# A change to a kernel

A Trainium2 kernel in raw Bass. Each change is traced through the code before it is run; then its result is given, and at the end why.

## The inputs

From the reference program:

~~~python
kernel_name = 'mk_xattn_ffn_d2_seqx_r8_2553f0'
~~~

The reference program's inputs, by name, type and shape:

~~~text
x: float32 [16, 64, 256]
ctx_512: float32 [16, 64, 64]
L0_ffn_router_w: float32 [8, 256]
L0_ffn_gate_w: float32 [8, 512, 256]
L0_ffn_up_w: float32 [8, 512, 256]
L0_ffn_down_w: float32 [8, 256, 512]
L1_xattn_Wq: float32 [2048, 256]
L1_xattn_w_kc_q: float32 [16, 128, 192]
L1_xattn_w_kc_kv: float32 [16, 128, 64]
L1_xattn_W_qr: float32 [16, 192, 64]
L1_xattn_W_kr: float32 [16, 64, 64]
L1_xattn_Wo: float32 [256, 2048]
L1_ffn_weight: float32 [256, 256]
L1_ffn_scale: float32 [256]
L1_ffn_expert_masks: float32 [32, 256, 256]
L1_ffn_router_w: float32 [32, 256]
~~~

## The kernel

This version passes the check below. Parts that the changes do not touch are left out, as marked.

~~~python
from contextlib import ExitStack
import numpy as np
import concourse.bass as bass
from concourse import mybir
F32, F32R, BF16, I32, U32 = mybir.dt.float32, mybir.dt.float32r, mybir.dt.bfloat16, mybir.dt.int32, mybir.dt.uint32
ALU, ACT, AX = mybir.AluOpType, mybir.ActivationFunctionType, mybir.AxisListType
P = 128
NT = 8
H = 256
S = 64
NPAIR = 16
NKV = 8
HD = 8
KVW = 2 * 2 * 4 * S
KV_TILE = KVW + 2 * NKV * 2 * (HD + 1)
EPS = 1e-5
MAGIC = 1.5 * 2.0 ** 23
NE = 8
FF = 512
NBLK = 24
XROW = 258
# ... lines 22 to 31 left out
NU = NH // 2
KD = 128
QD = 192
# ... lines 35 to 40 stand in the diff
C_W = C_QCOS + 3 * 2 * S
Q_SCALE = float(np.float32(1.0) / np.sqrt(np.float32(HD)))
class Chain:
    def __init__(self, eng, sem):
        self.eng, self.sem, self.base, self.n = eng, sem, 0, 0
    def __call__(self, ins):
        self.n += 1
        ins.then_inc(self.sem, 1)
# ... lines 49 to 55 left out
class Routing:
    def __init__(self, sb, s, n_e, n_blk, choices):
        n = choices * NT
        self.n_e, self.n_blk, self.choices = n_e, n_blk, choices
        self.logits = sb(f"logits{s}", [P, NT, n_e])
        self.top = sb(f"top{s}", [P, NT, 8])
        self.top_i = sb(f"top_i{s}", [P, NT, 8], U32)
# ... lines 63 to 66 left out
        self.counts = sb(f"counts{s}", [P, 3, n_e])
        self.counts_i = sb(f"counts_i{s}", [P, 2, n_e], I32)
# ... lines 69 to 75 stand in the diff
def build(nc, x, ctx_in, cst_in, sel_in, kv_in, router_w, ffn_w, fold_in, rot_in,
          weight_t, scale, masks_t, router_dt, out):
    with ExitStack() as ctx:
        places = {}
        place = [SBUF_BASE]
        def sb(name, shape, dt=F32):
            n = int(np.prod(shape[1:])) * (2 if dt == BF16 else 4)
            at = place[0]
            place[0] = (at + n + 31) // 32 * 32
            places[name] = at
            return nc.alloc_sbuf_tensor_at(name, shape, dt, offset=at)
        def over(name, base, shape, dt):
            return nc.alloc_sbuf_tensor_at(name, shape, dt, offset=places[base])
        def sem(name):
            return ctx.enter_context(nc.semaphore(name))
        bank = [ctx.enter_context(nc.psum_tensor(f"bank{i}", [P, 512], F32)) for i in range(8)]
        X = sb("X", [P, NT, H])
        ctx_sb = sb("ctx_sb", [P, 3 * NT, S])
        ctxn, ctx2 = ctx_sb[:, 0:NT], ctx_sb[:, NT:]
        cst = sb("cst", [P, C_W])
        ident = sb("ident", [P, P], BF16)
        stats = sb("stats", [P, NT, 6])
        mv = sb("mv", [P, NT, 2])
        var = sb("var", [P, NT])
        half_bits = sb("half_bits", [P, NT], I32)
        rstd = sb("rstd", [P, NT])
        root_tmp = sb("root_tmp", [P, 2, NT])
        identf = sb("identf", [P, P])
        ones = sb("ones", [P, P])
        ones_b = sb("ones_b", [P, P], BF16)
        before = sb("before", [P, P], BF16)
        before_e = sb("before_e", [NE_D, NE_D])
# ... lines 108 to 113 stand in the diff
        kvr2 = sb("kvr2", [P, 2 * NT, S])
        kvrT = sb("kvrT", [P, NT * P])
# ... lines 116 to 122 left out
        W = sb("W", [P, NE, 3, 4 * H], BF16)
        r_raw = sb("r_raw", [NE, H])
        rT = sb("rT", [P, 2, NE])
        RB = Routing(sb, "_b", NE, NBLK, 2)
        below = sb("below", [P, NBLK, NE])
        block_e = sb("block_e", [P, NBLK])
        block_ei = sb("block_ei", [P, NBLK], U32)
        below2 = sb("below2", [P, NBLK, NE])
# ... lines 131 to 136 stand in the diff
        kv = sb("kv", [P, NT, KV_TILE])
        negsel = sb("negsel", [96, 4, 512], BF16)
# ... lines 139 to 154 left out
        xg = [sb(f"xg{i}", [P, XROW], BF16) for i in range(4)]
# ... lines 156 to 161 left out
        yg = sb("yg", [P, NT, 2, H])
        assert place[0] <= SBUF_END - 2 * 4 * NT * H
        place[0] = SBUF_END - 2 * 4 * NT * H
        XN = sb("XN", [P, NT, H])
# ... lines 166 to 168 left out
        f_rot = [sb(f"f_rot{i}", [S, R_W]) for i in range(2)]
        def fold_part(i, lo, n):
            return f_all[i][:, lo:lo + 2 * n].rearrange("p (h n) -> p h n", h=2)
        f_wq, f_kcq, f_wo, f_kv = ([fold_part(i, lo, n) for i in range(2)] for lo, n in ((0, H), (2 * H, QD), (2 * H + 2 * QD, H), (4 * H + 2 * QD, S)))
        VW = sb("VW", [P, NU, H])
# ... lines 174 to 183 left out
        AW_hi = [sb(f"AW_hi{i}", [P, 2, 2 * QD], F32R) for i in range(2)]
        place[0] = places["WE"]
        AW_lo = [sb(f"AW_lo{i}", [P, 2, 2 * QD], F32R) for i in range(2)]
# ... lines 187 to 233 left out
        dgT = sb("dgT", [P, NT, 2 * P])
        pT_d += xT
# ... lines 236 to 242 stand in the diff
        sel_loaded = sem("sel_loaded")
        consts_built, bconsts_built = sem("consts_built"), sem("bconsts_built")
# ... lines 245 to 256 left out
        XN_ready, XN_turned, XNT_ready, logits_ready = sem("XN_ready"), sem("XN_turned"), sem("XNT_ready"), sem("logits_ready")
# ... lines 258 to 261 left out
        gathered = [sem(f"gathered{i}") for i in range(4)]
        xg_turned, xgT_ready, block_w_ready, gu_ready, hid_scaled = (sem(n) for n in ("xg_turned", "xgT_ready", "block_w_ready", "gu_ready", "hid_scaled"))
# ... lines 264 to 270 stand in the diff
        A_ready, A_done = (sem(n) for n in ("A_ready", "A_done"))
        V_ready, V_done, M_ready, M_done = (sem(n) for n in ("V_ready", "V_done", "M_ready", "M_done"))
        q_ready, roped_ready, keyed, qrT_ready = (sem(n) for n in ("q_ready", "roped_ready", "keyed", "qrT_ready"))
        s_ready, s_less, s_exp, prob_ready = (sem(n) for n in ("s_ready", "s_less", "s_exp", "prob_ready"))
# ... lines 275 to 290 left out
        def inverse_root(dve, link, lo=0, hi=NT):
# ... lines 292 to 298 left out
        def positions(dve, link, R, start, nth, B):
            n = R.choices * NT
            link(dve.tensor_tensor(R.base[:], R.base[:], start[:, None, :].to_broadcast([P, NT, R.n_e]), ALU.add))
            for k in range(R.choices):
                link(dve.tensor_tensor(R.picked[:], R.hot[:, k], R.base[:], ALU.mult))
                link(dve.tensor_reduce(R.pos[:, 0, k * NT:(k + 1) * NT], R.picked[:], AX.X, ALU.add))
            pos, lo, blk = (R.pos[:, i, :] for i in range(3))
            link(dve.tensor_copy(R.pos_i[:], pos))
# ... lines 307 to 313 stand in the diff
                c = slice(k * NT, (k + 1) * NT)
                dve.tensor_tensor(R.of_block[:, 1, c], R.of_block[:, 0, c],
                                  cst[:, C_TILE:C_TILE + NT, None].to_broadcast([P, NT, R.n_blk]), ALU.mult)
            dve.tensor_scalar(R.of_block[:, 2], R.of_block[:, 0], cst[:, C_ROW:C_ROW + 1], None, ALU.mult)
            dve.tensor_tensor(R.at_row[:], lo[:, :, None].to_broadcast([P, n, P]),
# ... lines 319 to 324 stand in the diff
            for back in range(NT):
                pe.matmul(B[:, back * n_e:n], (ones_b if back else before)[:], hot[:, 0:n - back * n_e],
# ... lines 327 to 331 left out
        def sort(pe, R, B, nth):
            pe.wait_ge(spots_ready, nth)
            n = R.choices * NT
            for c in range(n):
                for part in (1, 2):
# ... lines 337 to 342 stand in the diff
            link(ins)
            for t in range(NT):
                ins = dve.max_index(R.top_i[:, t, :], R.top[:, t, :], R.logits[:, t, :])
            link(ins)
        def mark(dve, link, R):
            link(dve.tensor_copy(R.top_f[:], R.top_i[:, :, 0:R.choices]))
# ... lines 349 to 352 left out
        def _(sp):
            def load_x(c):
                sp.dma_start(X[:, 2 * c:2 * c + 2, :], x.rearrange("(t p) d -> p t d", p=P)[:, 2 * c:2 * c + 2, :]).then_inc(x_loaded[c], 16)
            def load_kv(t):
                sp.dma_start(kv[:, t, :], kv_in[t]).then_inc(kv_loaded[t % 4], 16)
            def load_expert(e):
                sp.dma_start(raw[e % 3][:].rearrange("p m n -> p (m n)"), ffn_w[e]).then_inc(raw_loaded[e % 3], 16)
            load_x(0)
            load_kv(0)
            sp.dma_start(negsel[:].bitcast(F32).rearrange("p a n -> p (a n)"), sel_in).then_inc(sel_loaded, 16)
# ... lines 363 to 369 left out
            sp.dma_start(cst[:], cst_in).then_inc(cst_loaded, 16)
            sp.dma_start(ctx_sb[:].rearrange("p b d -> p (b d)"), ctx_in).then_inc(ctx_loaded, 16)
            sp.dma_start(r_raw[:], router_w).then_inc(r_loaded, 16)
            for e in range(3, NE):
                load_kv(e)
                sp.wait_ge(raw_used, e - 2)
                load_expert(e)
            def load_fold(u):
                sp.dma_start(f_all[u % 2][:], fold_in[u]).then_inc(f_loaded[u % 2], 16)
                sp.dma_start(f_rot[u % 2][:], rot_in[u]).then_inc(f_loaded[u % 2], 16)
            sp.wait_ge(raw_used, NE)
            for par in range(2):
                load_fold(par)
# ... lines 383 to 393 stand in the diff
            def load_masks(part, lo, hi):
                sp.dma_start(WE[:, lo:hi], masks_t[lo:hi].rearrange("e p n -> p e n")).then_inc(m_loaded[part], 16)
            for u in range(2, NU):
                sp.wait_ge(M_ready, u - 1)
# ... lines 398 to 400 left out
            sp.wait_ge(keyed, 2 * NU + 2)
            for n, (lo, hi) in enumerate(MASKS_LATE):
                load_masks(1 + n // 2, lo, hi)
            sp.wait_ge(sorted_stored, 16 * NT)
            sorted_rows = x_sorted.rearrange("(b p) d -> p b d", p=P)
            for g in range(4):
                sp.dma_start(dg[:, 2 * g:2 * g + 2, 0:H], sorted_rows[:, 2 * g:2 * g + 2, 0:H]).then_inc(dg_loaded[g], 16)
            for g in range(2):
                sp.dma_start(dg[:, 4 * g:4 * g + 4, H:], sorted_rows[:, 4 * g:4 * g + 4, H:]).then_inc(rest_loaded, 16)
        @block.gpsimd
        def _(pool):
# ... lines 412 to 419 left out
            pool.memset(ones_b[:], 1.0).then_inc(bconsts_built, 1)
            link(pool.memset(before[:], 0.0))
            pool.affine_select(out=before[:], in_=before[:], compare_op=ALU.is_ge, fill=1.0, base=0,
                               pattern=[[-1, P]], channel_multiplier=1).then_inc(bconsts_built, 1)
            link(pool.memset(before_e[:], 0.0))
            pool.affine_select(out=before_e[:], in_=before_e[:], compare_op=ALU.is_ge, fill=1.0, base=0,
                               pattern=[[-1, NE_D]], channel_multiplier=1).then_inc(bconsts_built, 1)
# ... lines 427 to 431 left out
            for dst, src in ((kvr2[:], ctx2), (kvr[:, :, 0, :], ctxn)):
                n = src.shape[1]
                r = rot[:, 0:n, :]
                cos = cst[:, None, C_KCOS:C_KCOS + S].to_broadcast([P, n, S])
                sin = cst[:, None, C_KSIN:C_KSIN + S].to_broadcast([P, n, S])
                link(pool.tensor_tensor(dst, src, cos, ALU.mult))
                link(pool.tensor_tensor(r[:, :, 0:32], src[:, :, 32:64], sin[:, :, 0:32], ALU.mult))
# ... lines 439 to 459 stand in the diff
                if late < 0:
# ... lines 461 to 468 left out
            for t in range(NT):
                pool.wait_ge(XN_d_ready, t + 1)
                pool.indirect_dma_start(out=x_sorted, out_offset=bass.IndirectOffsetOnAxis(ap=slot_u[:, t:t + 1], axis=0),
                                        in_=pay[:, t, :], in_offset=None).then_inc(sorted_stored, 16)
            pool.memset(acc[:], 0.0).then_inc(acc_cleared, 1)
            for b in range(NT):
                pool.wait_ge(z_final, b + 1)
                pool.indirect_dma_start(out=out, out_offset=bass.IndirectOffsetOnAxis(ap=dg[:, b, 2 * H:].bitcast(U32), axis=0),
                                        in_=dg[:, b, H:2 * H], in_offset=None).then_inc(out_stored, 16)
            pool.wait_ge(out_stored, 16 * NT)
        @block.tensor
        def _(pe):
            pe.wait_ge(consts_built, 3)
            def keys(t, kvl, bb, kvhalf):
                at = (bb * 2 + kvhalf) * 4 * S
                return kv[32 * kvl:32 * kvl + 32, t, at:at + 4 * S]
            def values(t, bb, head):
                at = KVW + (bb * NKV + head) * 2 * (HD + 1)
# ... lines 487 to 529 left out
            def weigh(t):
                if t:
                    pe.wait_ge(att_read, t)
                for r in range(2):
                    pe.wait_ge(turned_read, 4 * t + 2 * r + 2)
                    for kvhalf in range(2):
                        blk = kvhalf * 2 + r
                        for bb in range(2):
                            for j in range(4):
                                kvl, parity = 2 * r + j // 2, j % 2
                                at = (kvhalf * 2 + parity) * P + bb * S
# ... lines 541 to 554 left out
            for t in range(NT):
# ... lines 556 to 568 left out
                if t + 1 < NT:
                    turn_max(t + 1)
# ... lines 571 to 576 stand in the diff
            for k in range(2):
                mm = pe.transpose(bank[3][:, k * NE:(k + 1) * NE], r_raw[:, k * P:(k + 1) * P], identf[0:NE, 0:NE])
            mm.then_inc(r_turned, 1)
            pe.wait_ge(XN_ready, 1)
# ... lines 581 to 607 left out
            def gate_up(j, par, e):
                pe.wait_ge(xgT_ready, j + 2)
                pe.wait_ge(hid_done, j + 1)
# ... lines 611 to 621 left out
            def down(j, par, e):
                pe.wait_ge(hT_ready, j + 2)
                pe.wait_ge(y_copied, j + 1)
                for k in range(4):
# ... lines 626 to 631 stand in the diff
                    gate_up(j - 1, (j - 1) % 2, expert_of(j - 1))
            with pe.Fori(0, NBLK // 4 - 1) as i:
# ... lines 634 to 640 left out
            for j in range(NBLK - 4, NBLK):
                e_down = expert_of(j)
                turn_hidden(j, j % 2)
# ... lines 644 to 683 stand in the diff
                            mm = pe.matmul(bank[g][:], a[:, k, c * P:(c + 1) * P], b[:, k, g * 512:(g + 1) * 512],
                                           start=k == 0 and i == 0, stop=k == 1 and i == 2)
# ... lines 686 to 700 left out
                pe.wait_ge(V_done, u + 1)
# ... lines 702 to 708 left out
            def scores(u, last=False):
                pe.wait_ge(qrT_ready, 2 * u + 4)
                pe.wait_ge(A_split, 2 * u + (2 if last else 4))
                pe.sem_inc(pe_waited, 1)
# ... lines 713 to 726 left out
            def contexts(u):
                pe.wait_ge(probT_ready, 2 * u + 2)
                pe.sem_inc(pe_waited, 1)
                for n in range(2 * NT):
                    for h in range(2):
                        b = (n + NT * h) % (2 * NT)
# ... lines 733 to 750 stand in the diff
            scores(0)
            with pe.Fori(0, NU // 2 - 1) as i:
                for u, q, par in ((2 * i + 1, i + 1, 1), (2 * i + 2, i + 1, 0)):
                    rotated(u, par)
                    fold(u + 1, q, 1 - par)
# ... lines 756 to 761 left out
            pe.wait_ge(s_less, 2 * (NU - 1) + 4)
# ... lines 763 to 849 left out
        def _(act):
# ... lines 851 to 863 left out
            def over_mean(e):
                act.wait_ge(w_rec_ready, e + 1)
                act.activation(raw[e % 3][:, 0, :], raw[e % 3][:, 0, :], ACT.Identity, scale=w_rec[e % 2][:, 0:1],
                               bias=magic[:]).then_inc(w_scaled, 1)
            def magnitudes(e, m):
# ... lines 869 to 872 left out
                ins = act.activation(W[:, e, m, :], raw[e % 3][:, m, :], ACT.Abs, accum_out=w_sum[e % 2][:, m:m + 1])
                if m == 2:
                    ins.then_inc(w_summed, 1)
            def outputs(t):
# ... lines 877 to 879 left out
                act.activation(o_sb[:], bank[6][:], ACT.Copy).then_inc(pv_read, 1)
            act.wait_ge(magic_set, 1)
            act.activation(o_sb[:, 0:1], magic[:], ACT.Exp, scale=0.0).then_inc(table_loaded, 1)
# ... lines 883 to 887 left out
            for t in range(NT):
# ... lines 889 to 896 left out
                for kvl in range(1, 4):
                    if t + 1 < NT:
# ... lines 899 to 904 stand in the diff
                act.wait_ge(XN_turned, h + 1)
                act.activation(XNT[:, :, 2 * h * P:2 * (h + 1) * P], bank[4 + h % 4][:].rearrange("p (k n) -> p k n", k=2),
                               ACT.Copy).then_inc(XNT_ready, 1)
            act.wait_ge(xs_ready, 1)
            for t in range(NT):
                act.activation(xq32[:, t, :], XN[:, t, :], ACT.Identity, scale=row_max[:, 1, t:t + 1], bias=magic[:]).then_inc(xq_ready, 1)
            act.wait_ge(gap_ready, 1)
            act.activation(gate[:, 1, :], gate[:, 0, :], ACT.Exp).then_inc(gate_exp, 1)
            act.sem_inc(xgT_ready, 1)
            act.sem_inc(hT_ready, 1)
            act.sem_inc(y_copied, 1)
            def rows(j, par, r):
                act.wait_ge(xg_turned, j + 1)
                act.activation(hs[r][:, 0:1], xg[r][:, H:H + 2].bitcast(F32), ACT.Copy, scale=block_w[:, 0, bass.ds(j, 1)])
                act.activation(xgT[par][:], bank[0].bitcast(BF16)[:, 0:H], ACT.Copy).then_inc(xgT_ready, 1)
            def relus(j, par):
                act.wait_ge(gu_ready, j + 1)
                act.wait_ge(hid_done, j + 1)
                act.activation(relu[par][:], bank[1 + par][:], ACT.Relu).then_inc(relu_ready, 1)
            def hidden_scaled(j, r):
                act.wait_ge(h_scale_ready, j + 1)
                act.activation(hid[r][:], hid[r][:], ACT.Identity, scale=hs[r][:, 4:5], bias=magic[:]).then_inc(hid_scaled, 1)
            def hidden_rows(j, par):
                act.wait_ge(h_turned, j + 3)
# ... lines 929 to 935 stand in the diff
                rows(j, j % 2, j)
                if j:
# ... lines 938 to 944 stand in the diff
                    hidden_rows(j, r % 2)
                    rows(j + 4, r % 2, r)
                    relus(j + 3, (r + 1) % 2)
                    outputs(j, 2 * i + r // 2, r % 2, r)
            for j in range(NBLK - 4, NBLK):
                if j + 1 < NBLK:
                    hidden_scaled(j + 1, (j + 1) % 4)
                hidden_rows(j, j % 2)
# ... lines 953 to 969 stand in the diff
                    act.activation(prob[:, :, h, :], prob[:, :, h, :], ACT.Exp).then_inc(s_exp, 1)
            def queries(u):
                for g in range(2):
                    act.wait_ge(keyed, 2 * u + g + 3)
                    act.wait_ge(s_ready, u + 1)
                    act.activation(qrT[:, g * 512:(g + 1) * 512], bank[2 + g][:], ACT.Copy).then_inc(qrT_ready, 1)
            def probs(u):
                for g in range(2):
                    act.wait_ge(prob_turned, 2 * u + g + 1)
                    act.wait_ge(c_ready, u + 1)
                    act.activation(probT[:, g * 512:(g + 1) * 512], bank[6 + g][:], ACT.Copy).then_inc(probT_ready, 1)
            def contexts(u):
                act.wait_ge(c_ready, u + 2)
# ... lines 983 to 989 stand in the diff
                               ACT.Copy).then_inc(XNT_ready, 1)
            queries(0)
            fold(1, 1)
            exps(0)
            with act.Fori(0, NU // 2 - 1) as i:
# ... lines 995 to 1006 left out
            def copy_logits(t):
                act.wait_ge(l_ready, t + 1)
                act.activation(l_d[:, t, :], bank[6 + t % 2][:, 0:NE_D], ACT.Copy).then_inc(l_copied, 1)
# ... lines 1010 to 1017 left out
            for batch, tiles in enumerate((range(FIRST_ROWS), range(FIRST_ROWS, NT))):
# ... lines 1019 to 1023 left out
                for t in tiles:
                    act.activation(pay[:, t, 0:H], pay[:, t, H:2 * H], ACT.Identity, scale=row_scale[:, 0, t:t + 1],
                                   bias=row_scale[:, 1, t:t + 1]).then_inc(XN_d_ready, 1)
# ... lines 1027 to 1048 left out
        def _(dve):
# ... lines 1050 to 1052 left out
            def statistics(tiles):
                for t in tiles:
                    ins = dve.bn_stats(stats[:, t, :], X[:, t, :])
                link(ins)
            def aggregate():
                for t in range(NT):
                    ins = dve.bn_aggr(mv[:, t, :], stats[:, t, :])
                link(ins)
                link(dve.tensor_scalar(var[:], mv[:, :, 1], EPS, None, ALU.add))
                inverse_root(dve, link)
            def query_scale(lo, hi):
                for t in range(lo, hi):
                    ins = dve.bn_aggr(mv[:, t, :], stats[:, t, :])
# ... lines 1066 to 1106 left out
            def over_mean(e):
                dve.wait_ge(w_rec_ready, e + 1)
                for m in (1, 2):
                    ins = dve.tensor_scalar(raw[e % 3][:, m, :], raw[e % 3][:, m, :], w_rec[e % 2][:, m:m + 1], MAGIC, ALU.mult, ALU.add)
                link(ins)
            def below_one(e, m, n):
                ins = dve.tensor_scalar(W[:, e, m:m + n, :], raw[e % 3][:, m:m + n, :], MAGIC, 1.0, ALU.subtract, ALU.min)
# ... lines 1114 to 1126 left out
            for c in range(1, NT // 2):
                dve.wait_ge(x_loaded[c], 16)
                for t in (2 * c, 2 * c + 1):
                    ins = dve.bn_stats(stats[:, t, :], X[:, t, :])
# ... lines 1131 to 1154 left out
            def normalise():
                aggregate()
                for t in range(NT):
                    ins = dve.tensor_scalar(XN[:, t, :], X[:, t, :], mv[:, t, 0:1], rstd[:, t:t + 1], ALU.subtract, ALU.mult)
                ins.then_inc(XN_ready, 1)
# ... lines 1160 to 1174 left out
            dve.tensor_tensor(gate[:, 0, :], RB.top[:, :, 1], RB.top[:, :, 0], ALU.subtract).then_inc(gap_ready, 1)
            mark(dve, link, RB)
            dve.tensor_tensor(RB.hot_b[:], RB.hot[:, 0], RB.hot[:, 1], ALU.add).then_inc(hot_ready, 1)
# ... lines 1178 to 1187 left out
            link(dve.tensor_tensor_scan(upto, ones[:, 0:NE], n_blocks, 0.0, ALU.mult, ALU.add))
            link(dve.tensor_tensor(start, upto, n_blocks, ALU.subtract))
            link(dve.tensor_scalar(start, start, float(P), None, ALU.mult))
            positions(dve, link, RB, start, 1, bank[5])
            link(dve.tensor_tensor(below[:], upto[:, None, :].to_broadcast([P, NBLK, NE]),
                                   cst[:, C_IOTA:C_IOTA + NBLK, None].to_broadcast([P, NBLK, NE]), ALU.is_le))
# ... lines 1194 to 1199 stand in the diff
            link(dve.tensor_tensor(below[:], block_e[:, :, None].to_broadcast([P, NBLK, NE]),
                                   cst[:, None, C_IOTA:C_IOTA + NE].to_broadcast([P, NBLK, NE]), ALU.is_equal))
            for k in range(2):
                link(dve.tensor_tensor(below2[:], below[:], w_prod[:, k:k + 1, :].to_broadcast([P, NBLK, NE]), ALU.mult))
                link(dve.tensor_reduce(block_w[:, k, :], below2[:], AX.X, ALU.add))
            dve.sem_inc(block_w_ready, 1)
            dve.sem_inc(hid_done, 2)
            def hidden(j, r):
# ... lines 1208 to 1212 left out
                dve.tensor_tensor(hid[r][:], hid[r][:], bank[3 + par][:], ALU.mult).then_inc(hid_done, 1)
                dve.wait_ge(hid_done, j + 3)
# ... lines 1215 to 1219 left out
            def integers(j, par, r):
                dve.wait_ge(hid_scaled, j + 1)
                dve.wait_ge(h_turned, j + 1)
                dve.tensor_scalar(hid_q[par][:], hid[r][:], MAGIC, None, ALU.subtract).then_inc(hq_ready, 1)
# ... lines 1224 to 1227 left out
            with dve.Fori(1, NBLK // 4) as i:
# ... lines 1229 to 1231 left out
                    integers(4 * i + r - 1, (r - 1) % 2, (r - 1) % 4)
                link.leave(NBLK // 4 - 1, 16)
# ... lines 1234 to 1243 stand in the diff
                                  mask_m[:, None, :].to_broadcast([P, 2, 2 * P]), ALU.mult).then_inc(M_done, 1)
            def rope(u, n):
# ... lines 1246 to 1249 left out
                for r in range(2):
                    at = C_QCOS + (2 * c + r) * S
                    ins = dve.tensor_tensor(roped[n][:, r, :].rearrange("p (b s) -> p b s", s=S), src,
                                            cst[:, None, at:at + S].to_broadcast([P, 8, S]), ALU.mult)
                ins.then_inc(roped_ready, 1)
            def less_max(u, h):
                dve.wait_ge(s_ready, u + 2)
                dve.wait_ge(prob_turned, 2 * u + 0) if not isinstance(u, int) or u else None
                src = bank[4 + h][:].rearrange("p (t l) -> p t l", l=S)
                link(dve.tensor_reduce(s_stat[:, h, 0, :], src, AX.X, ALU.max))
                dve.tensor_tensor(prob[:, :, h, :], src, s_stat[:, h, 0, :, None].to_broadcast([P, NT, S]), ALU.subtract).then_inc(s_less, 1)
            def by_sum(u, h):
                dve.wait_ge(s_exp, 2 * u + h + 1)
# ... lines 1263 to 1277 stand in the diff
                                  XNT_hi[:, :, 2 * h * P:2 * (h + 1) * P].bitcast(F32), ALU.subtract).then_inc(XNT_split, 1)
            for n in range(NUNIT):
                rope(0, n)
            fold(1, 1)
            dve.wait_ge(d_loaded, 48)
            link(dve.tensor_scalar(w_raw[:], w_raw[:], 2.0, MAGIC, ALU.mult, ALU.add))
# ... lines 1284 to 1316 left out
            def scales(lo, hi):
                for t in range(lo, hi):
                    ins = dve.bn_aggr(mv[:, t, :], stats[:, t, :])
# ... lines 1320 to 1405 left out
            def pairs_d(i, last):
                packs = [blocks_of(8 // PACK * i + g) for g in range(8 // PACK)]
                for r in range(8):
# ... lines 1409 to 1412 left out
                    at = acc[:, bass.ds(b, 1), :] if r % 2 else dg[:, bass.ds(b, 1), H:2 * H]
                    at = at.rearrange("p a o -> p (a o)")
# ... lines 1415 to 1421 left out
def constants():
# ... lines 1423 to 1427 left out
    pos = np.arange(S, dtype=np.float32)
# ... lines 1429 to 1438 left out
    for ch in range(3):
        f = (ch * P + p) % QD
        for r, table in enumerate((cos, sin)):
            at = C_QCOS + (2 * ch + r) * S
# ... lines 1443 to 1447 left out
    return np.repeat(one, S, axis=1).view(np.float32)
# ... lines 1449 to 1466 left out
    return np.stack(parts, axis=2)
# ... lines 1468 to 1506 left out
~~~

## The check

Each version is built for the chip and then run in the instruction-level simulator with its race detector on. The run must end, and the outputs must be finite and agree with the reference within bounds. A version can fail by a data race, a semaphore race, a deadlock, NaN or inf, wrong values, a read of memory that it has not written, or a refusal by the build. The simulator fills memory that was never written with NaN and refuses most reads of bytes that still belong to an earlier tile.

## Change 1, to the kernel above

~~~diff
--- before.py
+++ after.py
@@ -35,6 +35,8 @@
 NUNIT = 6
 F_W = 4 * H + 2 * QD + 2 * S
 R_W = 4 * QD + P
+A_BANKS, V_BANK = (4, 5), 2
+A_BANKS_0, V_BANK_0 = (7, 0), 1
 UNITS = [(0, 0), (0, 1), (2, 0), (2, 1), (1, 0), (1, 1)]
 SBUF_BASE, SBUF_END = 16512, 229344
 C_IOTA, C_ROW, C_TILE, C_KCOS, C_KSIN, C_QCOS = 0, 128, 129, 137, 201, 265
@@ -69,7 +71,6 @@
         self.picked = sb(f"picked{s}", [P, NT, n_e])
         self.pos = sb(f"pos{s}", [P, 3, n])
         self.pos_i = sb(f"pos_i{s}", [P, n], I32)
-        self.y_index = sb(f"y_index{s}", [P, n], U32)
         self.at_row = sb(f"at_row{s}", [P, n, P], BF16)
         self.of_block = sb(f"of_block{s}", [P, 3, n, n_blk], BF16)
         self.owner = sb(f"owner{s}", [P, n_blk], U32)
@@ -108,6 +109,8 @@
         row_max = sb("row_max", [P, 4, NT])
         mask_m = sb("mask_m", [P, 2 * P])
         gate = sb("gate", [P, 2, NT])
+        slot = sb("slot", [P, NBLK], U32)
+        less_mean_q = sb("less_mean_q", [P, NT])
         kvr_place = place[0]
         kvr = sb("kvr", [P, NT, 2, S])
         rot = sb("rot", [P, 2 * NT, S])
@@ -131,6 +134,10 @@
         block_w = sb("block_w", [P, 2, NBLK])
         w_prod = sb("w_prod", [P, 2, NE])
         hs = [sb(f"hs{i}", [P, 6]) for i in range(4)]
+        slot_part = sb("slot_part", [P, 2, NT, NBLK], BF16)
+        slot_of = sb("slot_of", [P, 2, NBLK])
+        spare = sb("spare", [P, NBLK])
+        slot_f = sb("slot_f", [P, 2, NBLK])
         a_place = place[0]
         qn = [sb(f"qn{i}", [P, H]) for i in range(2)]
         rstd_q = sb("rstd_q", [P, NT])
@@ -236,7 +243,7 @@
         assert place[0] <= SBUF_END
         x_sorted = nc.dram_tensor("x_sorted", (NT * P, PAY), F32).ap()
         x_rows = nc.dram_tensor("x_rows", (NT * P, XROW // 2), U32).ap()
-        y_rows = nc.dram_tensor("y_rows", (NBLK * P, H), F32).ap()
+        y_rows = nc.dram_tensor("y_rows", ((2 * NT + NBLK) * P, H), F32).ap()
         ctx_loaded, cst_loaded, out_stored = sem("ctx_loaded"), sem("cst_loaded"), sem("out_stored")
         x_loaded = [sem(f"x_loaded{i}") for i in range(NT // 2)]
         kv_loaded = [sem(f"kv_loaded{t}") for t in range(4)]
@@ -264,7 +271,9 @@
         h_scale_ready, relu_ready = sem("h_scale_ready"), sem("relu_ready")
         hid_done, hq_ready, h_turned, hT_ready, y_ready, y_copied = (sem(n) for n in ("hid_done", "hq_ready", "h_turned", "hT_ready", "y_ready", "y_copied"))
         y_stored = [sem(f"y_stored{i}") for i in range(2)]
-        y_back, x2_ready, XNT_split = [sem(f"y_back{t}") for t in range(NT)], sem("x2_ready"), sem("XNT_split")
+        slot_parts_ready, slot_summed, slot_ready = (sem(n) for n in ("slot_parts_ready", "slot_summed", "slot_ready"))
+        y_back, x2_ready, XNT_split = [sem(f"y_back{c}") for c in range(NT // 2)], sem("x2_ready"), sem("XNT_split")
+        scales_q_ready, XN_acted = sem("scales_q_ready"), sem("XN_acted")
         kv_rotated, kv_turned, kvrT_ready = sem("kv_rotated"), sem("kv_turned"), sem("kvrT_ready")
         f_loaded = [sem(f"f_loaded{i}") for i in range(2)]
         A_split = sem("A_split")
@@ -307,7 +316,6 @@
             link(dve.tensor_scalar(R.pos_i[:], R.pos_i[:], 7, None, ALU.arith_shift_right))
             link(dve.tensor_copy(blk, R.pos_i[:]))
             link(dve.scalar_tensor_tensor(lo, blk, -float(P), pos, ALU.mult, ALU.add))
-            link(dve.tensor_copy(R.y_index[:], pos))
             link(dve.tensor_tensor(R.of_block[:, 0], blk[:, :, None].to_broadcast([P, n, R.n_blk]),
                                    cst[:, None, C_IOTA:C_IOTA + R.n_blk].to_broadcast([P, n, R.n_blk]), ALU.is_equal))
             for k in range(R.choices):
@@ -319,6 +327,11 @@
                               cst[:, None, C_IOTA:C_IOTA + P].to_broadcast([P, n, P]), ALU.is_equal).then_inc(spots_ready, 1)
             dve.wait_ge(owner_summed, nth)
             dve.tensor_copy(R.owner[:], B[:, 0:R.n_blk]).then_inc(owner_ready, 1)
+            dve.wait_ge(bconsts_built, 4)
+            for k in range(2):
+                ins = dve.tensor_tensor(slot_part[:, k], R.of_block[:, 0, k * NT:(k + 1) * NT],
+                                        slot_of[:, k:k + 1, :].to_broadcast([P, NT, NBLK]), ALU.mult)
+            ins.then_inc(slot_parts_ready, 1)
         def count(pe, hot_of, n_e, B, done):
             hot = hot_of[:].rearrange("p t e -> p (t e)")
             n = NT * n_e
@@ -337,6 +350,10 @@
                     mm = pe.matmul(B[:, 0:R.n_blk], R.at_row[:, c, :], R.of_block[:, part, c, :],
                                    start=c == 0 and part == 1, stop=c == n - 1 and part == 2)
             mm.then_inc(owner_summed, 1)
+            pe.wait_ge(slot_parts_ready, 1)
+            for c in range(n):
+                mm = pe.matmul(bank[7][:, 0:R.n_blk], R.at_row[:, c, :], slot_part[:, c // NT, c % NT, :], start=c == 0, stop=c == n - 1)
+            mm.then_inc(slot_summed, 1)
         def best(dve, link, R):
             for t in range(NT):
                 ins = dve.max(R.top[:, t, :], R.logits[:, t, :])
@@ -383,11 +400,11 @@
             sp.wait_ge(xrow_ready, 1)
             sp.dma_start(x_rows.rearrange("(t p) d -> p t d", p=P), xrow[:].bitcast(U32)).then_inc(xrow_stored, 16)
             for par in range(2):
-                sp.sem_inc(y_stored[par], 16)
-            with sp.Fori(0, NBLK // 2) as i:
-                for par in range(2):
-                    sp.wait_ge(y_copied, 2 * i + par + 2)
-                    sp.dma_start(y_rows[bass.ds((2 * i + par) * P, P), :], y[par][:]).then_inc(y_stored[par], 16)
+                sp.wait_ge(y_stored[par], 16 * (NBLK // 2))
+            y_by_tile = y_rows[0:2 * NT * P].rearrange("(k t p) d -> p k t d", k=2, p=P)
+            for c in range(NT // 2):
+                for k in range(2):
+                    sp.dma_start(yg[:, 2 * c:2 * c + 2, k, :], y_by_tile[:, k, 2 * c:2 * c + 2]).then_inc(y_back[c], 16)
             sp.wait_ge(x2_ready, NT)
             for dst, src in ((w_raw[:].rearrange("p k o -> p (k o)"), weight_t), (o_scale[:], scale), (rdT[:].rearrange("p k e -> p (k e)"), router_dt)):
                 sp.dma_start(dst, src).then_inc(d_loaded, 16)
@@ -439,21 +456,25 @@
                 link(pool.tensor_tensor(r[:, :, 32:64], src[:, :, 0:32], sin[:, :, 32:64], ALU.mult))
                 link(pool.tensor_tensor(dst, dst, r, ALU.add))
             pool.tensor_copy(kvr[:, :, 1, :], kvr[:, :, 0, :]).then_inc(kv_rotated, 1)
+            link(pool.tensor_scalar(spare[:], cst[:, C_IOTA:C_IOTA + NBLK], float(P), float(2 * NT * P), ALU.mult, ALU.add))
+            link(pool.tensor_scalar(slot_of[:, 0, :], spare[:], -1.0, None, ALU.mult))
+            pool.tensor_scalar(slot_of[:, 1, :], spare[:], -1.0, float(NT * P), ALU.mult, ALU.add).then_inc(bconsts_built, 1)
             pool.wait_ge(xrow_stored, 16)
             pool.wait_ge(owner_ready, 1)
-            for j in range(NBLK):
-                if j >= 4:
+            for j in range(NBLK + 8):
+                if 4 <= j < NBLK:
                     pool.wait_ge(xgT_ready, j - 2)
                     pool.wait_ge(gathered[j % 4], 16 * (j // 4))
-                pool.indirect_dma_start(out=xg[j % 4][:].bitcast(U32), out_offset=None, in_=x_rows,
-                                        in_offset=bass.IndirectOffsetOnAxis(ap=RB.owner[:, j:j + 1], axis=0)).then_inc(gathered[j % 4], 16)
-            for par in range(2):
-                pool.wait_ge(y_stored[par], 16 * (NBLK // 2) + 16)
-            for t in range(NT):
-                for k in range(2):
-                    c = k * NT + t
-                    pool.indirect_dma_start(out=yg[:, t, k, :], out_offset=None, in_=y_rows,
-                                            in_offset=bass.IndirectOffsetOnAxis(ap=RB.y_index[:, c:c + 1], axis=0)).then_inc(y_back[t], 16)
+                if j < NBLK:
+                    pool.indirect_dma_start(out=xg[j % 4][:].bitcast(U32), out_offset=None, in_=x_rows,
+                                            in_offset=bass.IndirectOffsetOnAxis(ap=RB.owner[:, j:j + 1], axis=0)).then_inc(gathered[j % 4], 16)
+                if j == 8:
+                    pool.wait_ge(slot_ready, 1)
+                if j >= 8:
+                    b = j - 8
+                    pool.wait_ge(y_copied, b + 2)
+                    pool.indirect_dma_start(out=y_rows, out_offset=bass.IndirectOffsetOnAxis(ap=slot[:, b:b + 1], axis=0),
+                                            in_=y[b % 2][:], in_offset=None).then_inc(y_stored[b % 2], 16)
             pool.wait_ge(wT_ready, 1)
             for n, (lo, hi) in enumerate(MASKS_EARLY + MASKS_LATE):
                 late = n - len(MASKS_EARLY)
@@ -571,6 +592,10 @@
                 turn_probs(t, 3)
             weigh(NT - 1)
             turn_outputs(NT - 1)
+            pe.wait_ge(kv_rotated, 1)
+            for t in range(NT):
+                mm = pe.transpose(bank[t // 4][:, (t % 4) * P:(t % 4 + 1) * P], kvr[:, t].rearrange("p a d -> p (a d)"), identf[:])
+            mm.then_inc(kv_turned, 1)
             pe.wait_ge(bconsts_built, 3)
             pe.wait_ge(x1_ready, NT)
             pe.wait_ge(r_loaded, 16)
@@ -626,6 +651,31 @@
                     mm = pe.matmul(bank[6][:, 0:H], hidT[par][:, k * P:(k + 1) * P],
                                    W[:, bass.ds(e, 1), 2, k * H:(k + 1) * H].rearrange("p a o -> p (a o)"), start=k == 0, stop=k == 3)
                 mm.then_inc(y_ready, 1)
+            def fold_queries(u, q, par, banks):
+                pe.wait_ge(f_loaded[par], 32 * q + 32)
+                for c in range(2):
+                    if banks == A_BANKS:
+                        pe.wait_ge(s_less, 2 * u + 1 + c)
+                    for h in range(2):
+                        mm = pe.matmul(bank[banks[c]][:, h * QD:(h + 1) * QD], f_wq[par][:, h, c * P:(c + 1) * P],
+                                       f_kcq[par][:, h, :], start=True, stop=True)
+                    mm.then_inc(A_ready, 1)
+            def fold_values(u, par, at):
+                for h in range(2):
+                    mm = pe.matmul(bank[at][h * S:(h + 1) * S, 0:H], f_kv[par][:, h, :], f_wo[par][:, h, :], start=True, stop=True)
+                mm.then_inc(V_ready, 1)
+            def fold_keys(u, par):
+                for r in range(2):
+                    for c, (at, n) in enumerate(((0, 64), (64, 128), (192, 64))):
+                        k0 = 64 if c == 2 else 0
+                        mm = pe.matmul(bank[3][:, r * 2 * P + at:r * 2 * P + at + n],
+                                       f_rot[par][:, r * 2 * QD + c * P:r * 2 * QD + (c + 1) * P],
+                                       f_rot[par][:, 4 * QD + k0:4 * QD + k0 + n], start=True, stop=True)
+                mm.then_inc(M_ready, 1)
+            def fold(u, q, par):
+                fold_queries(u, q, par, A_BANKS)
+                pe.wait_ge(qrT_ready, 2 * u + 2)
+                fold_values(u, par, V_BANK)
             for j in range(4):
                 turn_rows(j, 0, j)
                 if j:
@@ -644,40 +694,24 @@
                 if j + 3 < NBLK:
                     gate_up(j + 3, (j + 1) % 2, expert_of(j + 3))
                 down(j, j % 2, e_down)
+                if j == NBLK - 4:
+                    fold_queries(0, 0, 0, A_BANKS_0)
+                if j == NBLK - 3:
+                    pe.wait_ge(hid_done, NBLK + 1)
+                    fold_values(0, 0, V_BANK_0)
+                if j == NBLK - 2:
+                    fold_keys(0, 0)
             pe.sem_inc(keyed, 2)
             pe.sem_inc(s_ready, 1)
             pe.sem_inc(c_ready, 1)
-            pe.wait_ge(kv_rotated, 1)
             pe.wait_ge(y_copied, NBLK + 1)
-            for t in range(NT):
-                mm = pe.transpose(bank[4 + t // 4][:, (t % 4) * P:(t % 4 + 1) * P], kvr[:, t].rearrange("p a d -> p (a d)"), identf[:])
-            mm.then_inc(kv_turned, 1)
-            pe.wait_ge(kvrT_ready, 2)
-            def fold(u, q, par):
-                pe.wait_ge(f_loaded[par], 32 * q + 32)
-                for c in range(2):
-                    pe.wait_ge(s_less, 2 * u + 1 + c)
-                    for h in range(2):
-                        mm = pe.matmul(bank[4 + c][:, h * QD:(h + 1) * QD], f_wq[par][:, h, c * P:(c + 1) * P],
-                                       f_kcq[par][:, h, :], start=True, stop=True)
-                    mm.then_inc(A_ready, 1)
-                pe.wait_ge(qrT_ready, 2 * u + 2)
-                for h in range(2):
-                    mm = pe.matmul(bank[2][h * S:(h + 1) * S, 0:H], f_kv[par][:, h, :], f_wo[par][:, h, :], start=True, stop=True)
-                mm.then_inc(V_ready, 1)
-            def fold_keys(u, par):
-                for r in range(2):
-                    for c, (at, n) in enumerate(((0, 64), (64, 128), (192, 64))):
-                        k0 = 64 if c == 2 else 0
-                        mm = pe.matmul(bank[3][:, r * 2 * P + at:r * 2 * P + at + n],
-                                       f_rot[par][:, r * 2 * QD + c * P:r * 2 * QD + (c + 1) * P],
-                                       f_rot[par][:, 4 * QD + k0:4 * QD + k0 + n], start=True, stop=True)
-                mm.then_inc(M_ready, 1)
             def rotated(u, par):
                 pe.wait_ge(A_split, 2 * u + 2)
                 def project(n):
                     c, g = UNITS[n]
                     pe.wait_ge(roped_ready, NUNIT * u + n + 1)
+                    if isinstance(u, int) and u == 0 and n == 1:
+                        pe.wait_ge(XNT_split, NT // 2)
                     terms = ((AW_hi[par], XNT_hi), (AW_hi[par], XNT_lo), (AW_lo[par], XNT_hi))
                     for k in range(2):
                         for i, (a, b) in enumerate(terms):
@@ -733,18 +767,20 @@
                         mm = pe.matmul(bank[6 + b // NT][h * S:(h + 1) * S, (b % NT) * S:(b % NT + 1) * S], kvr2[h * S:(h + 1) * S, b, :],
                                        probT[h * S:(h + 1) * S, b * S:(b + 1) * S], start=True, stop=True)
                 mm.then_inc(c_ready, 1)
-            fold(0, 0, 0)
-            fold_keys(0, 0)
             pe.wait_ge(V_done, 1)
             pe.wait_ge(M_done, 1)
-            pe.wait_ge(XN_ready, 2)
+            pe.wait_ge(kvrT_ready, 2)
             for h in range(NT // 2):
+                if h == 0:
+                    pe.wait_ge(XN_ready, 2)
+                if h == NT // 4:
+                    pe.wait_ge(XN_acted, NT // 2)
                 for k in range(2):
                     for t in range(2):
                         mm = pe.transpose(bank[h][:, (2 * k + t) * P:(2 * k + t + 1) * P],
                                           XN[:, 2 * h + t, k * P:(k + 1) * P], identf[:])
                 mm.then_inc(XN_turned, 1)
-            pe.wait_ge(XNT_split, NT // 2)
+            pe.wait_ge(XNT_split, NT // 4)
             rotated(0, 0)
             fold(1, 0, 1)
             fold_keys(1, 1)
@@ -899,6 +935,9 @@
                         magnitudes(t + 1, kvl - 1)
                     unturn_probs(t, kvl)
             outputs(NT - 1)
+            act.wait_ge(kv_turned, 1)
+            for h in range(2):
+                act.activation(kvrT[:, h * 512:(h + 1) * 512], bank[h][:], ACT.Copy).then_inc(kvrT_ready, 1)
             act.wait_ge(r_turned, 1)
             act.activation(rT[:].rearrange("p k e -> p (k e)"), bank[3][:, 0:2 * NE], ACT.Copy).then_inc(r_ready, 1)
             for h in range(NT // 2):
@@ -929,7 +968,8 @@
                 act.activation(hidT[par][:], bank[5].bitcast(BF16)[:, 0:FF], ACT.Copy).then_inc(hT_ready, 1)
             def outputs(j, h, par, r):
                 act.wait_ge(y_ready, j + 1)
-                act.wait_ge(y_stored[par], 16 * h + 16)
+                if h:
+                    act.wait_ge(y_stored[par], 16 * h)
                 act.activation(y[par][:], bank[6][:, 0:H], ACT.Copy, scale=hs[r][:, 5:6]).then_inc(y_copied, 1)
             act.wait_ge(block_w_ready, 1)
             for j in range(4):
@@ -938,7 +978,7 @@
                     relus(j - 1, (j - 1) % 2)
                 if j == 2:
                     hidden_scaled(0, 0)
-            with act.Fori(0, NBLK // 4 - 1) as i:
+            for i in range(NBLK // 4 - 1):
                 for r in range(4):
                     j = 4 * i + r
                     hidden_scaled(j + 1, (r + 1) % 4)
@@ -953,17 +993,14 @@
                 if j + 3 < NBLK:
                     relus(j + 3, (j + 1) % 2)
                 outputs(j, j // 2, j % 2, j % 4)
-            act.wait_ge(kv_turned, 1)
-            for h in range(2):
-                act.activation(kvrT[:, h * 512:(h + 1) * 512], bank[4 + h][:], ACT.Copy).then_inc(kvrT_ready, 1)
             act.sem_inc(qrT_ready, 2)
             act.sem_inc(ctxT_ready, 2)
-            def fold(u, par):
+            def fold(u, par, banks=A_BANKS, at=V_BANK):
                 for c in range(2):
                     act.wait_ge(A_ready, 2 * u + c + 1)
-                    act.activation(AW_hi[par][:, c, :], bank[4 + c][:, 0:2 * QD], ACT.Copy).then_inc(A_done, 1)
+                    act.activation(AW_hi[par][:, c, :], bank[banks[c]][:, 0:2 * QD], ACT.Copy).then_inc(A_done, 1)
                 act.wait_ge(V_ready, u + 1)
-                act.activation(VW[:, bass.ds(u, 1), :].rearrange("p a o -> p (a o)"), bank[2][:, 0:H], ACT.Copy).then_inc(V_done, 1)
+                act.activation(VW[:, bass.ds(u, 1), :].rearrange("p a o -> p (a o)"), bank[at][:, 0:H], ACT.Copy).then_inc(V_done, 1)
             def exps(u):
                 for h in range(2):
                     act.wait_ge(s_less, 2 * u + h + 5)
@@ -983,7 +1020,10 @@
                 for g in range(2):
                     act.activation(ctxT[:, bass.ds(u, 1), g * 512:(g + 1) * 512].rearrange("p a n -> p (a n)"), bank[6 + g][:],
                                    ACT.Copy).then_inc(ctxT_ready, 1)
-            fold(0, 0)
+            fold(0, 0, A_BANKS_0, V_BANK_0)
+            act.wait_ge(scales_q_ready, 1)
+            for t in range(NT // 2, NT):
+                act.activation(XN[:, t, :], X[:, t, :], ACT.Identity, scale=rstd[:, t:t + 1], bias=less_mean_q[:, t:t + 1]).then_inc(XN_acted, 1)
             for h in range(NT // 2):
                 act.wait_ge(XN_turned, NT // 2 + h + 1)
                 act.activation(XNT_hi[:, :, 2 * h * P:2 * (h + 1) * P], bank[h][:].rearrange("p (k n) -> p k n", k=2),
@@ -1194,6 +1234,11 @@
             link(dve.tensor_reduce(block_e[:], below[:], AX.X, ALU.add))
             link(dve.tensor_scalar(block_e[:], block_e[:], float(NE - 1), None, ALU.min))
             dve.tensor_copy(block_ei[:], block_e[:]).then_inc(block_e_ready, 1)
+            dve.wait_ge(slot_summed, 1)
+            dve.tensor_scalar(slot_f[:, 0, :], bank[7][:, 0:NBLK], 0.0, cst[:, C_ROW:C_ROW + 1], ALU.is_ge, ALU.mult)
+            link(dve.tensor_tensor(slot_f[:, 1, :], spare[:], bank[7][:, 0:NBLK], ALU.add))
+            link(dve.tensor_tensor(slot_f[:, 1, :], slot_f[:, 1, :], slot_f[:, 0, :], ALU.add))
+            dve.tensor_tensor(slot[:], slot_f[:, 1, :], bank[5][:, 0:NBLK], ALU.add).then_inc(slot_ready, 1)
             link(dve.tensor_tensor(w_prod[:, 0, :], w_mean[:, :, 0], w_mean[:, :, 0], ALU.mult))
             link(dve.tensor_tensor(w_prod[:, 0, :], w_prod[:, 0, :], w_mean[:, :, 1], ALU.mult))
             link(dve.tensor_scalar(w_prod[:, 1, :], w_mean[:, :, 2], 1.0 / QMAX, None, ALU.mult))
@@ -1234,10 +1279,10 @@
             integers(NBLK - 1, (NBLK - 1) % 2, (NBLK - 1) % 4)
             dve.sem_inc(roped_ready, 2)
             dve.sem_inc(s_less, 4)
-            def fold(u, par):
+            def fold(u, par, banks=A_BANKS):
                 for c in range(2):
                     dve.wait_ge(A_done, 2 * u + c + 1)
-                    dve.tensor_tensor(AW_lo[par][:, c, :], bank[4 + c][:, 0:2 * QD], AW_hi[par][:, c, :].bitcast(F32),
+                    dve.tensor_tensor(AW_lo[par][:, c, :], bank[banks[c]][:, 0:2 * QD], AW_hi[par][:, c, :].bitcast(F32),
                                       ALU.subtract).then_inc(A_split, 1)
                 dve.wait_ge(M_ready, u + 1)
                 dve.tensor_tensor(MW[par][:], bank[3][:].rearrange("p (r n) -> p r n", r=2),
@@ -1263,15 +1308,19 @@
                 link(dve.tensor_reduce(s_stat[:, h, 1, :], prob[:, :, h, :], AX.X, ALU.add))
                 link(dve.reciprocal(s_stat[:, h, 2, :], s_stat[:, h, 1, :]))
                 dve.tensor_tensor(prob[:, :, h, :], prob[:, :, h, :], s_stat[:, h, 2, :, None].to_broadcast([P, NT, S]), ALU.mult).then_inc(prob_ready, 1)
-            fold(0, 0)
+            fold(0, 0, A_BANKS_0)
             for t in range(NT):
-                dve.wait_ge(y_back[t], 32)
+                dve.wait_ge(y_back[t // 2], 32)
                 link(dve.scalar_tensor_tensor(X[:, t, :], yg[:, t, 0, :], gate[:, 0, t:t + 1], X[:, t, :], ALU.mult, ALU.add))
                 dve.scalar_tensor_tensor(X[:, t, :], yg[:, t, 1, :], gate[:, 1, t:t + 1], X[:, t, :],
                                          ALU.mult, ALU.add).then_inc(x2_ready, 1)
                 dve.wait_ge(x2_ready, t + 1)
                 link(dve.bn_stats(stats[:, t, :], X[:, t, :]))
-            normalise()
+            aggregate()
+            dve.scalar_tensor_tensor(less_mean_q[:], mv[:, :, 0], -1.0, rstd[:], ALU.mult, ALU.mult).then_inc(scales_q_ready, 1)
+            for t in range(NT // 2):
+                ins = dve.tensor_scalar(XN[:, t, :], X[:, t, :], mv[:, t, 0:1], rstd[:, t:t + 1], ALU.subtract, ALU.mult)
+            ins.then_inc(XN_ready, 1)
             for h in range(NT // 2):
                 dve.wait_ge(XNT_ready, NT // 2 + h + 1)
                 dve.tensor_tensor(XNT_lo[:, :, 2 * h * P:2 * (h + 1) * P], bank[h][:].rearrange("p (k n) -> p k n", k=2),
~~~

### Trace

1. Hunks in order.
   - Constants: `A_BANKS_0 = (7, 0)`, `V_BANK_0 = 1`.
   - `y_index` is removed. `slot`, `less_mean_q`, `slot_part`, `slot_of`, `spare` and `slot_f` are added.
   - `y_rows` grows to 40*128 rows. New semaphores appear, and `y_back` becomes one per tile pair.
   - `positions` gains `slot_part`; `sort` gains matmuls into bank 7.
   - SP no longer stores y; it waits on `y_stored` and loads `yg` directly.
   - Pool builds `spare` and `slot_of`, and interleaves gathers with scatters into `y_rows`.
   - PE transposes kvr early into banks 0 and 1, and does fold 0 inside the block tail (banks 7, 0, 1, 3).
   - ACT copies kvrT early, unrolls its block loop, and normalises XN tiles 4..7.
   - DVE computes `slot` and normalises only tiles 0..3.

2. Slot arithmetic. `spare[b] = 128b + 2048`; `slot_of[0] = -spare`, `slot_of[1] = 1024 - spare`. The one-hot matmul gives bank 7 at (row, b) as `slot_of[k][b]` for a row that holds a choice, else 0. A hit is at most -1024, so `is_ge 0` selects only empty rows. Hit: spare - spare + 1024k + owner = 1024k + token. Miss: 2048 + 128b + row + 0. The largest is 2048 + 2944 + 127 = 5119, and `y_rows` has 5120 rows. The bf16 `slot_part` values are multiples of 128, at most 39*128, so they are exact. All destinations are distinct, which the Trainium skill's DMA page asks of a scatter.

3. Who writes the slot inputs? DVE waits `bconsts_built, 4`; the fourth increment is on `slot_of[:, 1]`, and `spare` and `slot_of[:, 0]` before it are linked. PE's older wait on 3 is met by earlier increments of the same Pool stream. DVE's `slot_f[:, 0]` carries no increment, but the linked operation behind it does, and the queue is strict FIFO; the third operation reads after that link. Each addition takes one PSUM operand and one SBUF operand, which is legal. The `is_ge`/`mult` instruction takes one immediate and one [P, 1] pointer.

4. Are banks 5 and 7 still intact when `slot` reads them? Bank 5 is next written by the hidden transposes, whose input comes from `hq_ready`, incremented by DVE in `integers`, later in DVE order. Bank 7 is next written by `fold_queries` at block 20, also behind DVE's hidden work. Bank 7's earlier printed user is the h = 3 XN transpose, copied to XNT before logits can exist. Other users in lines 581 to 607 are left out.

5. Would `positions` break if called for another routing? The new code assumes two choices and NBLK. The only printed construction is `RB`, and the only printed call passes `RB`. The final routing uses `slot_u` and a scatter. Nothing printed shows a second call.

6. Pool loop by hand. j = 0..3 gathers; j = 4..7 gathers with the old waits. At j = 8: gather 8 needs `xgT_ready` 6, rows 0..4; then `slot_ready`, then `y_copied` 2, then scatter 0. ACT's order for block 0 is `rows(4)`, `relus(3)`, `outputs(0)`, so rows 4 need only gather 4. Middle, j = 16: gather 16 needs rows 12, and `outputs(8)` follows `rows(12)`. Last, j = 31: scatter 23 waits `y_copied` 25 = 1 + 24. Does ACT's wait on `y_stored` close a cycle? `outputs(2)` wants `y_stored[0]` 16 from scatter 0, already issued before gather 9. `outputs(23)` wants 16*11. No cycle.

7. `y_stored` counts. The initial increments of 16 are gone, and ACT's wait falls from 16h+16 to 16h with h = 0 skipped. Each parity ends at 12*16 = 192, which SP waits for. Scatter b+2 is issued only after `outputs(b+2)`, itself behind the completed scatter b, so one DMA is in flight per semaphore. The unrolled ACT loop makes `if h:` a Python test.

8. `yg` loads. Source `[:, k, 2c:2c+2]` is [128, 2, 256], matching `yg[:, 2c:2c+2, k, :]`. Two DMAs raise `y_back[c]` by 32, and DVE waits for the full 32. Each of the 2048 rows read is the hit of one (token, choice), so it was written. Every scatter has completed by then.

9. Early kvr transposes. PE waits `kv_rotated`; ACT waits `kv_turned` and then copies banks 0 and 1. Bank 0 is reused by `turn_rows(0)`, behind gathers, owner, logits and `XNT_ready`. ACT makes that last increment after its kvrT copies, in FIFO order. Whether attention's last readers of banks 0 and 1 are ordered before the transposes rests on left-out lines; PE has by then passed `weigh(NT - 1)` and its waits on `turned_read`. `kv_rotated` comes from Pool work on ctx and cst, printed with no dependence on routing.

10. Fold 0 in the tail. Block 20: `gate_up(23)` has waited `xgT_ready` 25, so ACT has read the last bank 0 rows before `fold_queries` writes bank 0. Block 21: `hid_done` 25 = 2 + 23 means hidden(22) is done, so bank 1's last gate value has been read through relu 22, and bank 3's last up value as well. Could that wait hang? gate_up(22) was issued at block 19, ACT's `relus(22)` is in its last unrolled trip, and DVE's integers(21) input is independent of what PE does next. No. Block 22 then writes bank 3 safely.

11. Overwriting the fold banks. The XN transposes write banks 0..3. PE waits `V_done` 1, so bank 1 has been read by ACT. It waits `M_done` 1, which DVE raises after both AW_lo subtractions and its own bank 3 read, so bank 0 is clear. Bank 2's last relu is covered by `y_copied` 25. ACT's first AW_hi write follows `outputs(NBLK - 1)`, after all `down` matmuls. `fold(1, 0, 1)` uses banks 4 and 5 with `s_less` 3 and 4, met by the initial 4, and `y_copied` 25 covers earlier users.

12. Split normalisation. DVE raises `scales_q_ready` on `less_mean_q = -mean*rstd`, after X, mv and rstd. ACT computes X*rstd + less_mean_q for tiles 4..7, raising `XN_acted` to 4. PE waits `XN_ready` 2 for h = 0, 1 and `XN_acted` 4 at h = 2, which reads tiles 4 and 5. The values equal the old formula up to rounding.

13. The weakened wait. `XNT_split` 2 covers columns 0..511. Unit 0 is (0, 0), group 0, bank 0, so those columns and bank suffice. Unit 1 is group 1 and waits for 4. Later rotations depend on `roped_ready`, raised after DVE's split loop.

14. Space. Net growth is 96+32+768+192+96+192-64 = 1312 bytes. The total cannot be formed because many allocations are left out. The new buffers stand before `kvr_place` and `a_place`, ahead of what the printed code starts there.

15. Weighing. No printed line gives a fault. The riskiest new access is the tail fold into banks 0, 1 and 3 beside live block work, closed by `xgT_ready` 25 and `pe.wait_ge(hid_done, NBLK + 1)`. The remaining doubt is attention's use of banks 0 and 1, and the space. The forecast is a pass.

Verdict before the run: it passes the check (chance of passing: 79 in 100).

### Result

The version passed the check. It also gave the right result on a Trainium2 chip.

## Why change 1 passed

A near version read memory that it had not written, or went out of bounds:

~~~text
RuntimeError: Attempt to read data for sbuf tensor slot_part_110 (id: 67) accessed memory that's uninitialized
~~~

From that version to this one:

~~~diff
--- before.py
+++ after.py
@@ -330,7 +330,7 @@
             dve.wait_ge(bconsts_built, 4)
             for k in range(2):
-                dve.tensor_tensor(slot_part[:, k], R.of_block[:, 0, k * NT:(k + 1) * NT],
-                                  slot_of[:, k:k + 1, :].to_broadcast([P, NT, NBLK]), ALU.mult)
-            dve.sem_inc(slot_parts_ready, 1)
+                ins = dve.tensor_tensor(slot_part[:, k], R.of_block[:, 0, k * NT:(k + 1) * NT],
+                                        slot_of[:, k:k + 1, :].to_broadcast([P, NT, NBLK]), ALU.mult)
+            ins.then_inc(slot_parts_ready, 1)
         def count(pe, hot_of, n_e, B, done):
             hot = hot_of[:].rearrange("p t e -> p (t e)")
~~~

The change could most easily have broken at the handoff of `slot_part` from DVE to PE. DVE writes it in two `dve.tensor_tensor` calls, and PE reads it as the moving operand of the bank 7 matmuls after `pe.wait_ge(slot_parts_ready, 1)`. The line that keeps this right is `ins.then_inc(slot_parts_ready, 1)`. It puts the increment on the k = 1 product, so it fires when that instruction completes. The k = 0 product is ahead of it in DVE's strict FIFO.

The near version ended with `dve.sem_inc(slot_parts_ready, 1)`. The rule is from the Trainium skill's PSUM page: semaphore operations are sequencer instructions, the sequencer waits only until earlier instructions are dispatched, and a trailing increment is no completion signal. PE could therefore pass its wait while a product was still unwritten. The message names `slot_part_110` as uninitialized. It does not name the reader, but the printed reads of that buffer are the matmuls in `sort`, so they are the likely one. The lines that differ are the increment and the `ins =` that it needs.

This version passed in the simulator and gave the right result on the chip. The near version on a chip is not run; by the same page the early increment is a real hazard there.

The trace in hindsight. The forecast was right, but the handoff that the near version breaks was never traced. Step 1 lists "`positions` gains `slot_part`", step 2 checks its values and step 3 asks who writes the inputs of `slot`, yet no step quotes `ins.then_inc(slot_parts_ready, 1)` or asks whether the increment follows the write. Step 15 ranks the tail fold as riskiest instead.

One sentence is false, without effect on the forecast. Step 3 says that each addition takes one PSUM operand and one SBUF operand. The middle one, `slot_f[:, 1, :]` plus `slot_f[:, 0, :]`, takes two SBUF operands. No addition takes two PSUM operands, so the step's conclusion stands. The recount agrees with the trace's numbers: the fourth `bconsts_built` increment, slots up to 5119 of 5120 rows, 1312 bytes of growth.

Steps 4, 5, 9 and 14 rested partly on left-out lines. The pass settles for the build and this simulator run the doubts about space and about the earlier users of banks 0 and 1.

To carry over. When a change adds a buffer that one engine computes and another reads, check that the semaphore increment is not a separate `sem_inc` after the last producing instruction with no wait for that instruction and no explicit drain between, which the sequencer may run before the write completes.
